# A change to a kernel

A Trainium2 kernel in raw Bass. Each change is traced through the code before it is run; then its result is given, and at the end why.

## The inputs

From the reference program:

~~~python
kernel_name = 'mk_adaln_d2_jaxref_r4_631f07'
~~~

The reference program's inputs, by name, type and shape:

~~~text
L0_attn_X: float32 [2, 2048, 256]
L0_attn_W_q: float32 [512, 256]
L0_attn_W_k: float32 [512, 256]
L0_attn_W_v: float32 [512, 256]
L0_attn_W_o: float32 [256, 512]
L0_attn_lambda_q1: float32 [16, 16]
L0_attn_lambda_k1: float32 [16, 16]
L0_attn_lambda_q2: float32 [16, 16]
L0_attn_lambda_k2: float32 [16, 16]
L0_attn_rms_scale: float32 [32]
L0_ffn_wg: float32 [256, 8]
L0_ffn_w1: float32 [8, 256, 512]
L0_ffn_w3: float32 [8, 256, 512]
L0_ffn_w2: float32 [8, 512, 256]
L0_c: float32 [2, 256]
L0_wmod: float32 [256, 1536]
L1_attn_wq: float32 [256, 256]
L1_attn_bq: float32 [256]
L1_attn_wk: float32 [256, 256]
L1_attn_bk: float32 [256]
L1_attn_wv: float32 [256, 256]
L1_attn_bv: float32 [256]
L1_attn_wo: float32 [256, 256]
L1_attn_bo: float32 [256]
L1_ffn_wg: float32 [256, 8]
L1_ffn_w1: float32 [8, 256, 1024]
L1_ffn_w2: float32 [8, 1024, 256]
L1_c: float32 [2, 256]
L1_wmod: float32 [256, 1536]
~~~

## The kernel

This version passes the check below. Parts that the changes do not touch are left out, as marked.

~~~python
from contextlib import ExitStack
import concourse.bass as bass
from concourse import mybir
F32 = mybir.dt.float32
BF16 = mybir.dt.bfloat16
I32 = mybir.dt.int32
ALU = mybir.AluOpType
ACT = mybir.ActivationFunctionType
AX = mybir.AxisListType
ds = bass.ds
P = 128
B, N, D = 2, 2048, 256
# ... lines 13 to 15 left out
GROUP = 512
GT = GROUP // P
NG = N // GROUP
H = 16
DV = 32
DH = 16
DQ = H * DV
NE = 8
CAP0, CAP1 = 1024, 512
HID0, HID1 = 512, 1024
BIG = 1.0e30
LN_EPS = 1e-5
DEN_EPS = 1e-6
LAMBDA_INIT = 0.8
CONSTS = {}
# ... lines 31 to 37 stand in the diff
def constants(np):
    c = np.zeros((P, N_CONSTS), np.float32)
    def put(name, value):
        a, b = CONSTS[name]
        c[:, a:b] = value
    p, m = np.arange(P)[:, None], np.arange(P)[None, :]
    put("ident", p == m)
    put("ones", 1.0)
    put("before", p < m)
    put("upto", p <= m)
    put("mask_q", np.where(m > p, -BIG, 0.0))
    put("mask_k", np.where(p > m, -BIG, 0.0))
    put("iota", m)
    put("part", p)
    put("headof", p // DH == np.arange(NE)[None, :])
    put("blockdiag", np.repeat(p // DH == np.arange(NE)[None, :], 17, axis=1))
# ... lines 54 to 60 stand in the diff
    engine.sem_inc(passed, 1)
class Counted:
    def __init__(self, engine, sem, base=0):
        self.engine, self.sem, self.base, self.n = engine, sem, base, 0
    def then(self, instruction):
        self.n += 1
        instruction.then_inc(self.sem, 1)
        self.engine.wait_ge(self.sem, self.base + self.n)
    def then_apart(self, instruction, passed):
        self.n += 1
        instruction.then_inc(self.sem, 1)
        wait_apart(self.engine, self.sem, self.base + self.n, passed)
class Core:
    def __init__(self, nc, ctx):
        self.nc, self.ctx = nc, ctx
        sb = self.sb
# ... lines 77 to 83 stand in the diff
        self.passed = ctx.enter_context(nc.semaphore("passed"))
    def sb(self, name, shape, dtype):
        return self.ctx.enter_context(self.nc.sbuf_tensor(name, shape, dtype))
    def c(self, name):
        a, b = CONSTS[name]
        return self.consts[:, a:b]
GATE_A, SHIFT_B, SCALE_B, GATE_B = range(4)
class stage(ExitStack):
# ... lines 92 to 94 left out
    def sb(self, n, shape, dtype):
        return self.enter_context(self.nc.sbuf_tensor(f"{self.name}_{n}", shape, dtype))
    def ps(self, n, shape, dtype=F32):
        return self.enter_context(self.nc.psum_tensor(f"{self.name}_{n}", shape, dtype))
    def sem(self, n):
        self.sems.append(self.enter_context(self.nc.semaphore(f"{self.name}_{n}")))
        return self.sems[-1]
# ... lines 102 to 104 left out
    def clear(self):
        with self.nc.Block() as block:
            @block.gpsimd
            def _(pool):
                for sem in self.sems:
                    pool.sem_clear(sem)
def setup(nc, core, X, consts, cT, wmod):
    with stage(nc, "setup") as s:
# ... lines 113 to 121 left out
        x_in, small_in, w_in, c_exp, steps, silu_ok, row_ok, row_used, pre_ok = (
            s.sem(n) for n in ("x_in", "small_in", "w_in", "c_exp_ok", "setup_steps", "silu_ok", "row_ok",
                               "row_used", "pre_ok"))
        block = s.engines()
        units = [(layer, b, half) for layer in range(2) for b in range(B) for half in range(2)]
        @block.sync
        def _(sp):
# ... lines 129 to 133 left out
            sp.dma_start(core.x[:], X.rearrange("b (t p) d -> p (b t) d", p=P)).then_inc(x_in, 16)
            sp.wait_ge(x_in, 16)
        @block.scalar
        def _(act):
            act.wait_ge(small_in, 48)
            act.activation(e[:], c[:], ACT.Exp, scale=-1.0).then_inc(c_exp, 1)
        @block.vector
        def _(dve):
# ... lines 142 to 148 stand in the diff
            link(dve.reciprocal(e[:], e[:]))
            link(dve.tensor_tensor(silu[:], c[:], e[:], ALU.mult))
            flat = silu[:].rearrange("p l k b -> p (l k b)")
            dve.tensor_copy(wide[:].rearrange("p l k b m -> p (l k b) m"),
                            flat.unsqueeze(2).broadcast_to([P, 2 * DC * B, P])).then_inc(silu_ok, 1)
            dve.wait_ge(pre_ok, 1)
            dve.tensor_copy(core.pre[:, :, 0:DC], ps_pre[:, :, 0:DC])
            dve.tensor_scalar(core.pre[:, :, DC:], ps_pre[:, :, DC:], 1.0, None, ALU.add)
            for n, (layer, b, half) in enumerate(units):
                dve.wait_ge(row_ok, n + 1)
                psum, row = ps_row[n % 4], core.rows[:, layer, b]
                at = 0 if half == 0 else D
                link(dve.tensor_scalar(sign[:], psum[:, at:at + D], 0.0, 2.0, ALU.is_ge, ALU.mult))
# ... lines 162 to 190 left out
        last = dve.bn_stats(stats[:, j], core.x[:, ds(g * GT + j, 1), :])
    chain.then_apart(last, core.passed)
    for j in range(GT):
        last = dve.bn_aggr(mv[:, j], stats[:, j])
# ... lines 195 to 203 left out
        last = dve.tensor_scalar(normed[:, j:j + 1, :], core.x[:, ds(g * GT + j, 1), :], mv[:, j, 0:1],
                                 rstd[:, j:j + 1], ALU.subtract, ALU.mult)
# ... lines 206 to 209 left out
        last = (b + 1) * NG - 1
# ... lines 211 to 213 left out
def project0(nc, core, wT, qk_parts, v_rows):
    with stage(nc, "project0") as s:
# ... lines 216 to 221 left out
        SLOTS = 4
# ... lines 223 to 226 left out
        RING = 6
        ps_o = [s.ps(f"ps_o{i}", [P, GROUP]) for i in range(RING)]
        QK = 2 * DQ // P
# ... lines 230 to 234 left out
        stored = [s.sem(f"stored{i}") for i in range(SLOTS)]
        v_stored = s.sem("v_stored")
        block = s.engines()
# ... lines 238 to 261 left out
        def _(act):
# ... lines 263 to 265 left out
            def step(b, g, next_b, after):
# ... lines 267 to 271 left out
                for o in range(QK + 1):
# ... lines 273 to 276 left out
                    if o > 0:
                        slot = (o - 1) % SLOTS
# ... lines 279 to 285 left out
        def _(pool):
            pool.sem_inc(parts_ok, SLOTS)
            def step(b, g, next_b, after):
                for o in range(QK):
                    pool.wait_ge(mid_ok, g * QK + o + 1)
                    pool.tensor_tensor(parts[:, o % SLOTS, 2], rest[:, o % SLOTS], parts[:, o % SLOTS, 1],
                                       ALU.subtract).then_inc(parts_ok, 1)
            run_ahead(pool, step)
        @block.vector
        def _(dve):
# ... lines 296 to 300 left out
            def step(b, g, next_b, after):
                for o in range(QK):
                    dve.wait_ge(hi_ok, g * QK + o + 1)
                    dve.wait_ge(parts_ok, g * QK + o + 1)
# ... lines 305 to 309 left out
                for j in range(GT):
                    o = QK + j
                    dve.wait_ge(out_ok, g * OUTS + o + 2)
                    dve.tensor_copy(v[:, j], ps_o[o % RING][:]).then_inc(out_used, 1)
# ... lines 314 to 316 left out
        def _(pe):
            pe.sem_inc(out_ok, 1)
            pe.wait_ge(w_in, 48)
            def turn(g):
# ... lines 321 to 326 left out
            def step(b, g, next_b, after):
                pe.wait_ge(hT_ok, (g + 1) * DC)
                for o in range(OUTS):
# ... lines 330 to 337 left out
                    for k in range(DC):
# ... lines 339 to 341 left out
                        else:
                            j = o - QK
                            last = pe.matmul(ps_o[o % RING][:], hT[:, k, j * P:(j + 1) * P], w[:, 2, k],
                                             start=(k == 0), stop=(k == DC - 1))
                    last.then_inc(out_ok, 1)
            turn(0)
            run_ahead(pe, step)
STRIPS = ((0, 0), (1, 1), (2, 0), (0, 1), (0, 2), (1, 0))
RUNS = (((0, 0, 3), (3, 0, 1), (4, 0, 2)), ((0, 0, 2), (2, 0, 3), (5, 0, 1)))
assert all([strip[which] for strip in STRIPS] == [part + n for _, part, count in RUNS[which] for n in range(count)]
           for which in range(2))
STACK = len(STRIPS) * DH
WITH_MAX = STACK + 3
HEADS = B * H
Q_TILES = N // GROUP
# ... lines 357 to 363 stand in the diff
    return isinstance(head, int) and head == 0
STACKS = 3
class Head:
    def __init__(self, i, n):
# ... lines 368 to 401 stand in the diff
            return max(0, kb * P - tq * GROUP)
        def width(m):
            a, jq, c = MAXIMA[m]
            return min(GROUP, (jq + 1) * P - c * GROUP)
        def maxima_at(k, alone):
            if alone:
                return range(len(MAXIMA)) if k == 0 else ()
            if not FIRST_MAX <= k < LAST_MAX:
                return ()
            work = [2 * GROUP + left(m) for m in range(FIRST_MAX, LAST_MAX)]
            before, at = sum(work[:k - FIRST_MAX]), work[k - FIRST_MAX]
            return range(before * len(MAXIMA) // sum(work), (before + at) * len(MAXIMA) // sum(work))
        def ends(k, after):
            for turn, end in enumerate(LAST):
                if end + after == k:
                    return turn, False
                if end + after == k + N_STEPS:
                    return turn, True
            return None
# ... lines 421 to 432 left out
        def _(sp):
            def load(to):
                nx = to.n if isinstance(to.n, int) else sp.snap(to.n)
                for which, stack in ((0, qs[to.at]), (1, ks[to.at])):
                    for strip, part, count in RUNS[which]:
                        sp.dma_start(stack[strip * DH:(strip + count) * DH].rearrange("p a t -> p (a t)"),
                                     qk_parts[part:part + count, which, ds(nx, 1)].rearrange(
                                         "s n (d a) t -> s (n d) (a t)", a=2)).then_inc(loaded[to.at], 16)
                sp.dma_start(vh[to.at][:], v_rows[:, ds(nx, 1)].rearrange("(k p) n e -> p k (n e)", p=P))\
                    .then_inc(loaded[to.at], 16)
            def step(head, after, later):
                if head is None:
                    load(after)
                if later is not None:
                    if head is not None and not is_first(head.n):
                        wait_apart(sp, score_ok, head.n * 2 * N_STEPS, core.passed)
                        wait_apart(sp, values_ok, head.n * N_STEPS, core.passed)
                    load(later)
                for turn in range(Q_TILES):
                    if head is not None and not (is_first(head.n) and turn == 0):
                        store(head.n, turn)
                if after is not None:
                    wait_apart(sp, parts_ok, after.n + 1, core.passed)
                    for part in range(3):
                        sp.dma_start(qs[after.at][STACK + part:STACK + part + 1].rearrange(
                            "p a (j t) -> p (a j) t", t=P), max_parts[:, part]).then_inc(parts_in, 16)
                else:
                    store(head.n + 1, 0)
            def store(head, turn):
# ... lines 462 to 480 stand in the diff
                if head is not None:
                    for k in range(1, N_STEPS, 2):
                        pool.wait_ge(values_ok, head.n * N_STEPS + k + 1)
                        to, lo = (k - 1) % RING_P, left(k)
                        pool.tensor_tensor(probs[:, to, :, lo:], probs[:, to, :, lo:], probs[:, k % RING_P, :, lo:],
                                           ALU.add).then_inc(pair_ok, 1)
# ... lines 487 to 544 stand in the diff
                        dve.tensor_reduce(neg_max[:], chunk_max[:].rearrange("p a j c -> p (a j) c"), AX.X, ALU.max,
                                          negate=True).then_inc(neg_ok, 1)
                        chain = Counted(dve, steps, after * 2)
                        m = len(MAXIMA)
                        psum = ps_m[m % RING_M][0:2 * K_TILES, 0:P]
                        dve.wait_ge(max_ok, after * N_MAX + m + 1)
                        dve.wait_ge(parts_in, (after + 1) * 48)
                        chain.then(dve.tensor_copy(max_parts[:, 0], psum))
                        dve.tensor_tensor(max_rest[:], psum, max_parts[:, 0], ALU.subtract).then_inc(max_used, 1)
                        dve.wait_ge(max_used, after * N_MAX + m + 1 + RING_M)
# ... lines 555 to 581 stand in the diff
                lo, n = left(k), 2 * k + a
                psum = ps_s[n % RING_S]
                if n >= RING_S:
                    pe.wait_ge(prob_ok, head * 2 * N_STEPS + n - RING_S + 1)
                elif not is_first(head):
                    pe.wait_ge(prob_ok, head * 2 * N_STEPS - (n == 0))
                diagonal = kb * P >= tq * GROUP
                last = pe.matmul(psum[:, lo:], ks[at][0:WITH_MAX, a, kb * P:(kb + 1) * P],
                                 qs[at][0:WITH_MAX, a, tq * GROUP + lo:(tq + 1) * GROUP], start=True,
                                 stop=not diagonal)
# ... lines 592 to 640 stand in the diff
                pe.wait_ge(max_used, after * N_MAX + m + 1)
                pe.transpose(ps_m[m % RING_M][0:2 * K_TILES, 0:P], neg_max[:], core.c("ident")).then_inc(max_ok, 1)
            def step(at_head, next_head, later):
                if at_head is None:
                    pe.wait_ge(loaded[0], LOADS * 16)
                    maxima(0, 0, range(len(MAXIMA)))
                    turn_maxima(0)
                    return
                head, at = at_head.n, at_head.at
                after, other = (None, None) if next_head is None else (next_head.n, next_head.at)
                if is_first(head):
                    pe.wait_ge(parts_in, (head + 2) * 48)
                    for n in range(RING_S):
                        score(head, at, n // 2, n % 2)
                score(head, at, 1, 1)
                for k in range(0, N_STEPS, 2):
                    items = [] if after is None else [*maxima_at(k, False), *maxima_at(k + 1, False)]
# ... lines 658 to 689 stand in the diff
        lam_in = s.sb("lam_in", [P, 4, H, DH], F32)
        lam_two = s.sb("lam_two", [P, 2, H], F32)
        lam = s.sb("lam", [P, H], F32)
# ... lines 693 to 699 stand in the diff
        gate = s.sb("gate", [P, B * NG // 2, D], F32)
        square = s.sb("square", [P, GT, H, DV], F32)
        mean = [s.sb(f"mean_sq{i}", [P, GT, H], F32) for i in range(2)]
        oT_sb = s.sb("oT_sb", [P, 2, DQ // P, P], F32)
        gated = s.sb("gated", [P, 2, D], F32)
        ps_h = [s.ps(f"ps_h{i}", [P, H, 2, DV]) for i in range(2)]
        ps_l = s.ps("ps_l", [P, GT, H, 2])
        ps_t = s.ps("ps_t3", [P, DQ // P, P])
# ... lines 708 to 710 left out
        (w_in, lam_prod, lam_exp, lam_ok, w_ok, recip_ok, steps, l_steps, turned_l, turned_h, two_ok, sub_ok, square_ok,
         mean_ok, root_ok, o_ok, turned_o, oT_ok, y_ok, x_ok) = (s.sem(n) for n in names)
        loaded = [s.sem(f"loaded{i}") for i in range(2)]
        block = s.engines()
# ... lines 715 to 724 left out
        def _(sp):
            for n, a in enumerate(lambdas):
                sp.dma_start(lam_in[:, n], a.rearrange("h d -> (h d)").partition_broadcast(P)
                             .rearrange("p (h d) -> p h d", h=H)).then_inc(w_in, 16)
# ... lines 729 to 732 left out
            def step(b, g, i, at):
                start = sp.snap(i * 2 * GROUP + at * GROUP)
                wait_apart(sp, turned_h, g * GT + 1, core.passed)
# ... lines 736 to 746 left out
        def _(act):
            act.wait_ge(lam_prod, 1)
            act.activation(lam_two[:], lam_two[:], ACT.Exp).then_inc(lam_exp, 1)
            def step(now, after, at, pair):
# ... lines 751 to 754 left out
                for j in range(GT):
                    act.wait_ge(y_ok, now * GT + j + 1)
                    act.wait_ge(turned_o, now * GT + j + 1)
                    act.activation(oT_sb[:, j % 2], ps_t[:], ACT.Copy).then_inc(oT_ok, 1)
# ... lines 759 to 772 left out
        def _(dve):
# ... lines 774 to 778 left out
            dve.tensor_reduce(lam_two[:, 1], lam_in[:, 2], AX.X, ALU.add).then_inc(lam_prod, 1)
# ... lines 780 to 788 left out
            def squares_of(after, j, at):
                dve.wait_ge(square_ok, after * GT + j + 1)
                dve.tensor_reduce(mean[at][:, j], square[:, j], AX.X, ALU.add).then_inc(steps, 1)
            def norm(now, at):
                dve.wait_ge(steps, (now + 1) * GT)
                dve.tensor_scalar(mean[at][:], mean[at][:], 1.0 / DV, LN_EPS, ALU.mult, ALU.add).then_inc(mean_ok, 1)
# ... lines 795 to 797 left out
                for j in range(GT):
                    dve.tensor_tensor(o[at][:, j], o[at][:, j], mean[at][:, j].unsqueeze(2)
                                      .broadcast_to([P, H, DV]), ALU.mult).then_inc(o_ok, 1)
            def invert_totals(after):
                dve.wait_ge(turned_l, after + 1)
                dve.reciprocal(recip[:], ps_l[:]).then_inc(l_steps, 1)
                dve.wait_ge(l_steps, 2 * after + 1)
                dve.tensor_tensor(recip[:, :, :, 1], recip[:, :, :, 1],
                                  lam[:].unsqueeze(1).broadcast_to([P, GT, H]), ALU.mult).then_inc(l_steps, 1)
                dve.wait_ge(l_steps, 2 * after + 2)
            def normalise(after, j):
                dve.wait_ge(turned_h, after * GT + j + 2 + GT)
                dve.tensor_tensor(two[:, j].rearrange("p h a d -> p (h a) d"),
                                  ps_h[j % 2][:].rearrange("p h a d -> p (h a) d"),
                                  recip[:, j].rearrange("p h a -> p (h a)").unsqueeze(2)
                                  .broadcast_to([P, 2 * H, DV]), ALU.mult).then_inc(two_ok, 1)
            def add(now, j, pair):
                t = now * GT + j
                dve.wait_ge(y_ok, t + 3)
                dve.tensor_tensor(gated[:, j % 2].unsqueeze(1), ps_y[j % 2][:].unsqueeze(1),
                                  gate[:, ds(pair, 1), :], ALU.mult).then_inc(x_ok, 1)
# ... lines 819 to 821 left out
            def step(now, after, at, pair):
# ... lines 823 to 827 left out
                for j in range(GT):
                    if after is not None and j + 1 < GT:
                        normalise(after, j + 1)
                    if now is not None:
                        add(now, j, pair)
# ... lines 833 to 835 left out
            dve.wait_ge(x_ok, B * NG * GT * 2 + 4)
        @block.tensor
        def _(pe):
            pe.sem_inc(turned_h, GT + 1)
            pe.wait_ge(w_ok, 1)
            pe.sem_inc(y_ok, 2)
            def turn_totals(after, place, pair):
# ... lines 843 to 849 stand in the diff
                for r in range(ROWS):
                    last = pe.transpose(ps_h[j % 2][:, 2 * r:2 * r + 2].rearrange("p h a d -> p (h a d)"),
                                        heads[place][:, r, j * P:(j + 1) * P], core.c("ident"))
                last.then_inc(turned_h, 1)
            def turn_back(now, j, at):
                pe.wait_ge(o_ok, now * GT + j + 1)
                for k in range(DQ // P):
                    last = pe.transpose(ps_t[:, k], o[at][:, j, 4 * k:4 * k + 4].rearrange("p h d -> p (h d)"),
                                        core.c("ident"))
                last.then_inc(turned_o, 1)
            def step(now, after, at, pair):
                if after is not None:
                    turn_totals(after, 1 - at, pair + at)
# ... lines 863 to 880 left out
def gates(nc, core, layer, wg, h_rows, scores):
    with stage(nc, f"gates{layer}") as s:
# ... lines 883 to 894 left out
        (w_in, steps, var_ok, std_ok, h_ok, turned, hT_ok, logits_ok, soft, exp_ok,
         scores_out) = (s.sem(n) for n in names)
        stored = [s.sem(f"stored{i}") for i in range(2)]
        block = s.engines()
# ... lines 899 to 906 left out
        def _(sp):
            sp.dma_start(w[:], wg.rearrange("(k p) n -> p k n", p=P)).then_inc(w_in, 16)
            sp.wait_ge(w_in, 16)
            for at in range(2):
                sp.sem_inc(stored[at], 16)
# ... lines 912 to 992 left out
def prefix(dve, pe_done, chain, mask, ps_in, ps_all, sums, out):
    dve.wait_ge(*pe_done)
    chain.then(dve.tensor_copy(sums[0][:], ps_all[:]))
    now, width = 0, 1
    while width < T:
# ... lines 998 to 1000 left out
        now, width = 1 - now, 2 * width
# ... lines 1002 to 1005 left out
def listing0(nc, core, place, slots):
    chunks = CAP0 // P
    with stage(nc, "list0") as s:
# ... lines 1009 to 1016 left out
        zeros = s.sb("zeros", [P, P], BF16)
        tokens = s.sb("tokens", [P, NE, chunks], F32)
        ps = s.ps("ps_list", [P, NE, 2, chunks])
        steps, marks_ok, zero_ok, low_ok, low_used, done = (s.sem(n) for n in (
            "steps", "marks_ok", "zero_ok", "low_ok", "low_used", "done"))
        block = s.engines()
# ... lines 1023 to 1065 left out
def route0(nc, core, scores, place):
    TOP_BIT = 29
    ROUNDS = (TOP_BIT + 1) // 2
    with stage(nc, "route0") as s:
# ... lines 1070 to 1073 left out
        add = s.sb("add", [P, NE], I32)
# ... lines 1075 to 1080 left out
        sums = [s.sb(f"sums{i}", [P, T, NE], F32) for i in range(2)]
# ... lines 1082 to 1088 left out
        block = s.engines()
# ... lines 1090 to 1146 left out
class Unit:
    def __init__(self, pair, n, per):
        if isinstance(pair, int):
            pair, n = pair + n // (2 * per), n % (2 * per)
        self.pair = pair + 1 if n >= 2 * per else pair
        self.u = pair * (2 * per) + n
        self.e = pair * 2 + n // per
        self.part, self.at = n % per, n // per % 2
# ... lines 1155 to 1162 left out
def experts0(nc, core, h_rows, slots, w1, w3, w2, added):
    CH = CAP0 // P
    UC = GT
    MC = HID0 // P
    UNITS = 2 * NE
    with stage(nc, "experts0") as s:
# ... lines 1169 to 1171 left out
        rows = [s.sb(f"gathered{i}", [P, UC, D + NE], F32) for i in range(2)]
        score = [s.sb(f"score{i}", [P, UC, 1], F32) for i in range(2)]
# ... lines 1174 to 1178 left out
        zeros = s.sb("zeros", [P, 4, D], F32)
# ... lines 1180 to 1189 left out
        block = s.engines()
# ... lines 1191 to 1304 left out
def project1(nc, core, added, wq, wk, wv, bq, bk, bv, qT, kT, v):
    with stage(nc, "project1") as s:
# ... lines 1307 to 1318 left out
        QK = 2 * DC
        VO = GT // 2
        ps_o = [s.ps(f"ps_o{i}", [P, GROUP]) for i in range(QK + VO)]
# ... lines 1322 to 1326 left out
        block = s.engines()
# ... lines 1328 to 1365 left out
        def _(pool):
            pool.sem_inc(sum_ok, QK)
            def step(b, g, next_b, after):
                for o in range(QK):
                    to = (qT, kT)[o // DC]
# ... lines 1371 to 1405 left out
        def _(pe):
            pe.sem_inc(out_ok, 1)
            pe.wait_ge(w_in, 6 * 16)
            def turn(g):
# ... lines 1410 to 1435 left out
def linear1(nc, core, wo, bo, qT, kT, v):
    CHUNKS = N // P
    G4 = H // 4
    HG = DC
    with stage(nc, "linear1") as s:
# ... lines 1441 to 1445 left out
        masked = [s.sb(f"masked{i}", [P, HG, NE, P], F32) for i in range(2)]
# ... lines 1447 to 1451 left out
        oT = s.sb("oT", [P, DC, P], F32)
        y = s.sb("y", [P, D], F32)
        zeros = s.sb("zeros", [P, 2 * NE * 32], BF16)
# ... lines 1455 to 1458 left out
        ps_o = ps_tok[:, 0:DC * P // 32].rearrange("p (k n) e -> p k (n e)", k=DC)
# ... lines 1460 to 1465 left out
        block = s.engines()
# ... lines 1467 to 1486 left out
        def _(pool):
            pool.sem_inc(x_ok, 1)
            pool.wait_ge(ready, 1)
            def step(b, old, now, new, newer, at):
                if new is not None:
                    other = 1 - at
# ... lines 1493 to 1518 left out
        def _(dve):
# ... lines 1520 to 1524 left out
            def first(b):
# ... lines 1526 to 1563 left out
        def _(pe):
# ... lines 1565 to 1569 left out
            def first(b):
# ... lines 1571 to 1573 left out
            def step(b, old, now, new, newer, at):
# ... lines 1575 to 1582 left out
                if now is not None:
                    pe.wait_ge(masked_ok, (now + 1) * HG)
                    pe.wait_ge(state_ok, now + (b + 1))
                    for g4 in range(G4):
                        hg, half = g4 // 2, g4 % 2
                        pe.matmul(ps_out[:, g4:g4 + 1], state[:, hg, 4 * half:4 * half + 4].rearrange("p h e -> p (h e)"),
                                  qT[:, hg:hg + 1, ds(now * P, P)], start=True, stop=False, skip_group_check=True)
                        for n in range(4):
                            h = 4 * g4 + n
                            last = pe.matmul(ps_out[32 * n:32 * n + 32, g4], vp[at][:, h], masked[at][:, hg, h % NE],
                                             start=False, stop=(n == 3), tile_position=(0, 32 * n),
                                             skip_group_check=True)
# ... lines 1595 to 1629 left out
def route1(nc, core, scores, source, weight):
    with stage(nc, "route1") as s:
        most = s.sb("most", [P, T], F32)
        other = s.sb("other", [P, T, NE], F32)
        mask = s.sb("mask", [P, T, NE], F32)
        sums = [s.sb(f"sums{i}", [P, T, NE], F32) for i in range(2)]
        row = s.sb("row", [P, T], F32)
# ... lines 1637 to 1640 left out
        block = s.engines()
# ... lines 1642 to 1672 left out
def listing1(nc, core, source, slots):
    COLS = NE * CAP1 // P
    PART = T // 4
    with stage(nc, "list1") as s:
# ... lines 1677 to 1685 left out
        ps = s.ps("ps_list", [P, 2, COLS])
        steps, marks_ok, low_ok, done = (s.sem(n) for n in ("steps", "marks_ok", "low_ok", "done"))
        block = s.engines()
# ... lines 1689 to 1719 left out
def experts1(nc, core, h_rows, slots, w1, w2, outputs):
    CH = CAP1 // P
    MC = HID1 // P
    RING = 4
    with stage(nc, "experts1") as s:
# ... lines 1725 to 1727 left out
        rows = [s.sb(f"gathered{i}", [P, CH, D], F32) for i in range(2)]
# ... lines 1729 to 1731 left out
        zeros = s.sb("zeros", [1, D], F32)
# ... lines 1733 to 1737 left out
        (zero_ok, zero_out, index_ok, turned, xT_ok, up_ok, hid_ok, relu_ok, down_ok, out_ok) = (
            s.sem(n) for n in names)
        w_in = [s.sem(f"w_in{i}") for i in range(2)]
        gathered = [s.sem(f"gathered{i}") for i in range(2)]
        stored = [s.sem(f"stored{i}") for i in range(2)]
        block = s.engines()
# ... lines 1744 to 1810 left out
        def _(pe):
            pe.sem_inc(turned, 2)
            def step(now, after):
# ... lines 1814 to 1830 left out
                if now is not None:
                    pe.wait_ge(hid_ok, (now.u + 1) * (MC // 2))
                    pe.wait_ge(relu_ok, (now.u + 1) * (MC // 2))
                    for n in range(2):
                        pe.wait_ge(out_ok, now.u * 2 + n + 1)
# ... lines 1836 to 1841 left out
def finish(nc, core, outputs, source, weight, result):
    HALF = 4
    RING = 2 * HALF
    with stage(nc, "finish") as s:
        index = [s.sb(f"index{i}", [P, HALF], I32) for i in range(2)]
        rows = [s.sb(f"rows{i}", [P, 1, D], F32) for i in range(RING)]
        gated = s.sb("gated", [P, RING, 1, D], F32)
        index_ok, gated_ok, x_ok, out = (s.sem(n) for n in ("index_ok", "gated_ok", "x_ok", "out"))
        gathered = [s.sem(f"gathered{i}") for i in range(RING)]
        block = s.engines()
        PAIRS = T // B // RING
# ... lines 1853 to 1857 left out
        def _(pool):
            def step(b, i):
                for half in range(2):
                    wait_apart(pool, gated_ok, i * RING + (half + 1) * HALF, core.passed)
                    pool.tensor_copy(index[half][:], source[:, ds(i * RING + half * HALF, HALF)]).then_inc(index_ok, 1)
                    wait_apart(pool, index_ok, i * 2 + (half + 1), core.passed)
                    for n in range(HALF):
                        pool.indirect_dma_start(rows[half * HALF + n][:, 0], None, outputs,
                                                bass.IndirectOffsetOnAxis(ap=index[half][:, n:n + 1], axis=0))\
                            .then_inc(gathered[half * HALF + n], 16)
# ... lines 1868 to 1883 left out
        def _(sp):
            view = result.rearrange("b (t p) d -> p (b t) d", p=P)
            def step(b, i):
                for half in range(2):
                    tile = sp.snap(i * RING + half * HALF)
                    wait_apart(sp, x_ok, i * RING + (half + 1) * HALF, core.passed)
                    sp.dma_start(view[:, ds(tile, HALF)], core.x[:, ds(tile, HALF)]).then_inc(out, 16)
            run(sp, step)
            sp.wait_ge(out, B * PAIRS * 2 * 16)
def program(nc, X, consts, cT0, wmod0, cT1, wmod1, wq0, wk0, wv0, wo0, lq1, lk1, lq2, lk2, rms_scale, wg0, e_w1,
            e_w3, e_w2, wq1, bq1, wk1, bk1, wv1, bv1, wo1, bo1, wg1, f_w1, f_w2, result):
# ... lines 1895 to 1901 stand in the diff
    outputs = nc.dram_tensor("experts1_out", (S + 1, D), F32, kind="Internal").ap()
    with ExitStack() as ctx:
        core = Core(nc, ctx)
        setup(nc, core, X, consts, (cT0, cT1), (wmod0, wmod1))
        project0(nc, core, (wq0, wk0, wv0), qk_parts, v_rows)
        attention0(nc, core, qk_parts, v_rows, oT, sums)
        attention0_out(nc, core, oT, sums, (lq1, lk1, lq2, lk2), rms_scale, wo0)
# ... lines 1909 to 1929 left out
def kernel(**inputs):
# ... lines 1931 to 1957 left out
    done = run_bass_kernel_spmd(nc, [{f"in_{name}": a for name, a in arrays.items()}], core_ids=[0])
    return done.results[0]["result"]
~~~

## The check

Each version is built for the chip and then run in the instruction-level simulator with its race detector on. The run must end, and the outputs must be finite and agree with the reference within bounds. A version can fail by a data race, a semaphore race, a deadlock, NaN or inf, wrong values, a read of memory that it has not written, or a refusal by the build. The simulator fills memory that was never written with NaN and refuses most reads of bytes that still belong to an earlier tile.

## Change 1, to the kernel above

~~~diff
--- before.py
+++ after.py
@@ -31,7 +31,7 @@
 _at = 0
 for _name, _width in (("ident", P), ("ones", P), ("before", P), ("upto", P), ("mask_q", P), ("mask_k", P),
                       ("iota", P), ("part", 1), ("headof", NE), ("blockdiag", NE * 17), ("tile_of", T * NE),
-                      ("expert", NE), ("expert_base", NE), ("fold", 2 * H)):
+                      ("expert", NE), ("expert_base", NE)):
     CONSTS[_name] = (_at, _at + _width)
     _at += _width
 N_CONSTS = _at
@@ -54,7 +54,6 @@
     put("tile_of", np.repeat(np.arange(T), NE)[None, :])
     put("expert", np.arange(NE)[None, :])
     put("expert_base", np.arange(NE)[None, :] * CAP1)
-    put("fold", (p < 4 * H) & (p // 4 * 2 + p % 2 == np.arange(2 * H)[None, :]))
     return c
 def wait_apart(engine, sem, value, passed):
     engine.wait_ge(sem, value)
@@ -77,7 +76,6 @@
         self.x = sb("x", [P, T, D], F32)
         self.consts = sb("consts", [P, N_CONSTS], F32)
         self.ident_bf = sb("ident_bf", [P, P], BF16)
-        self.mask_q_bf = sb("mask_q_bf", [P, P], BF16)
         self.mask_k_bf = sb("mask_k_bf", [P, P], BF16)
         self.pre = sb("pre", [P, 2, 2 * DC, B], F32)
         self.rows = sb("rows", [P, 2, B, 4, D], F32)
@@ -142,7 +140,6 @@
             link = Counted(dve, steps).then
             dve.wait_ge(small_in, 48)
             dve.tensor_copy(core.ident_bf[:], core.c("ident"))
-            dve.tensor_copy(core.mask_q_bf[:], core.c("mask_q"))
             dve.tensor_copy(core.mask_k_bf[:], core.c("mask_k"))
             dve.wait_ge(c_exp, 1)
             link(dve.tensor_scalar(e[:], e[:], 1.0, None, ALU.add))
@@ -357,7 +354,8 @@
 K_TILES = N // P
 TURNS = tuple(range(Q_TILES))
 STEPS = [(turn, tq, kb) for turn, tq in enumerate(TURNS) for kb in range(GT * (tq + 1))]
-QUAD = 4
+PAIR = 2
+BLOCKS = GROUP // P // 2
 MAXIMA = [(a, jq, c) for a in range(2) for jq in range(K_TILES) for c in range(jq // GT + 1)]
 FIRST_MAX, LAST_MAX, TURN_MAX = 2, 32, 32
 def is_first(head):
@@ -368,34 +366,31 @@
         self.n, self.at, self.round = STACKS * i + n, n % STACKS, i + n // STACKS
 def attention0(nc, core, qk_parts, v_rows, oT, sums):
     with stage(nc, "attention0") as s:
-        RING_P, RING_S, RING_M, RING_O = 2 * QUAD, 3, 3, 2
+        RING_P, RING_S, RING_M, RING_O = 8, 3, 3, 2
         qs = [s.sb(f"q_stack{i}", [P, 2, N], BF16) for i in range(STACKS)]
         ks = [s.sb(f"k_stack{i}", [P, 2, N], BF16) for i in range(STACKS)]
         vh = [s.sb(f"v_head{i}", [P, K_TILES, DV], F32) for i in range(STACKS)]
         probs = s.sb("probs", [P, RING_P, 2, GROUP], F32)
-        odd = s.sb("odd_sb", [2 * DV, RING_O, GROUP], F32)
-        out = s.sb("out_sb", [2 * DV, RING_O, GROUP], F32)
-        total = s.sb("total_sb", [P, RING_O, GROUP], F32)
-        zeros = s.sb("zeros", [P, P + GROUP], BF16)
+        results = s.sb("results_sb", [P, RING_O, 2, BLOCKS, P], F32)
+        mask_wide = s.sb("mask_wide", [P, GROUP], F32)
         chunk_max = s.sb("chunk_max", [P, 2, K_TILES, Q_TILES], F32)
         neg_max = s.sb("neg_max", [P, 2 * K_TILES], F32)
         max_parts = s.sb("max_parts", [2 * K_TILES, 3, P], BF16)
         max_rest = s.sb("max_rest", [2 * K_TILES, P], F32)
         ps_s = [s.ps(f"ps_s{i}", [P, GROUP]) for i in range(RING_S)]
         ps_m = [s.ps(f"ps_m{i}", [P, GROUP]) for i in range(RING_M)]
-        ps_o = s.ps("ps_o", [P, GROUP])
-        ps_l = s.ps("ps_l", [P, GROUP])
+        ps_o = [s.ps(f"ps_o{i}", [P, 2, BLOCKS, P]) for i in range(RING_O)]
         names = ("ready", "score_ok", "prob_ok", "values_ok", "pair_ok", "ones_ok", "max_ok", "max_used", "steps",
-                 "neg_ok", "parts_ok", "parts_in", "odd_ok", "l_taken", "out_ok")
+                 "neg_ok", "parts_ok", "parts_in", "taken")
         (ready, score_ok, prob_ok, values_ok, pair_ok, ones_ok, max_ok, max_used, steps, neg_ok, parts_ok,
-         parts_in, odd_ok, l_taken, out_ok) = (s.sem(n) for n in names)
+         parts_in, taken) = (s.sem(n) for n in names)
         loaded = [s.sem(f"loaded{i}") for i in range(STACKS)]
-        out_stored = [s.sem(f"out_stored{i}") for i in range(RING_O)]
-        total_stored = [s.sem(f"total_stored{i}") for i in range(RING_O)]
+        stored = [s.sem(f"stored{i}") for i in range(RING_O)]
         block = s.engines()
         N_STEPS, N_MAX = len(STEPS), len(MAXIMA) + 1
         LOADS = len(RUNS[0]) + len(RUNS[1]) + 1
-        QUADS = N_STEPS // QUAD
+        PAIRS = N_STEPS // PAIR
+        STORES = 2 * 2
         LAST = [k for k, (_, tq, kb) in enumerate(STEPS) if kb == GT * (tq + 1) - 1]
         def left(k):
             _, tq, kb = STEPS[k]
@@ -462,19 +457,20 @@
                 tile, slot = TURNS[turn - 1], (turn - 1) % RING_O
                 h = head - 1 if turn == 0 else head
                 h = h if isinstance(h, int) else sp.snap(h)
-                for done, stored, to, results in ((out_ok, out_stored, oT, out[:, slot]),
-                                                  (l_taken, total_stored, sums, total[0:P:DV, slot])):
-                    wait_apart(sp, done, head * Q_TILES + turn + 1, core.passed)
-                    sp.dma_start(to[ds(h, 1), :, tile * GROUP:(tile + 1) * GROUP].rearrange("n e t -> (n e) t"),
-                                 results).then_inc(stored[slot], 16)
+                wait_apart(sp, taken, head * Q_TILES + turn + RING_O, core.passed)
+                for half in range(2):
+                    rows = slice(half * 2 * DV, (half + 1) * 2 * DV)
+                    sp.dma_start(oT[ds(h, 1), :, tile * GROUP:(tile + 1) * GROUP].rearrange(
+                        "n e (u v t) -> v (n e) u t", v=2, t=P)[half], results[rows, slot, 0]).then_inc(stored[slot], 16)
+                    sp.dma_start(sums[ds(h, 1), :, tile * GROUP:(tile + 1) * GROUP].rearrange(
+                        "n e (u v t) -> v (n e) u t", v=2, t=P)[half],
+                        results[half * 2 * DV:(half + 1) * 2 * DV:DV, slot, 1]).then_inc(stored[slot], 16)
             for slot in range(RING_O):
-                sp.sem_inc(out_stored[slot], 16)
-                sp.sem_inc(total_stored[slot], 16)
+                sp.sem_inc(stored[slot], STORES * 16)
             sp.sem_inc(parts_in, 48)
             run(sp, step)
             for slot in range(RING_O):
-                sp.wait_ge(out_stored[slot], 16 * (1 + HEADS * Q_TILES // RING_O))
-                sp.wait_ge(total_stored[slot], 16 * (1 + HEADS * Q_TILES // RING_O))
+                sp.wait_ge(stored[slot], STORES * 16 * (1 + HEADS * Q_TILES // RING_O))
         @block.gpsimd
         def _(pool):
             def step(head, after, later):
@@ -487,58 +483,54 @@
             run(pool, step)
         @block.scalar
         def _(act):
-            act.sem_inc(l_taken, 1)
-            def take_values(head, turn):
-                slot = turn % RING_O
-                if not (is_first(head) and turn < RING_O):
-                    act.wait_ge(out_ok, head * Q_TILES + turn)
-                act.wait_ge(values_ok, head * N_STEPS + LAST[turn] + 1)
-                act.activation(odd[:, slot], ps_o[2 * DV:], ACT.Copy).then_inc(odd_ok, 1)
-            def take_total(head, turn):
+            act.sem_inc(taken, RING_O)
+            def take(head, turn):
                 slot = turn % RING_O
                 if isinstance(head, int):
-                    act.wait_ge(total_stored[slot], ((head * Q_TILES + turn) // RING_O + 1) * 16)
+                    act.wait_ge(stored[slot], ((head * Q_TILES + turn) // RING_O + 1) * (STORES * 16))
                 else:
-                    act.wait_ge(total_stored[slot], (head * (Q_TILES // RING_O) + turn // RING_O + 1) * 16)
-                act.wait_ge(ones_ok, head * QUADS + (LAST[turn] + 1) // QUAD + 2)
-                act.activation(total[:, slot], ps_l[:], ACT.Copy).then_inc(l_taken, 1)
+                    act.wait_ge(stored[slot], (head * (Q_TILES // RING_O) + turn // RING_O + 1) * (STORES * 16))
+                act.wait_ge(values_ok, head * N_STEPS + LAST[turn] + 1)
+                act.wait_ge(ones_ok, head * PAIRS + (LAST[turn] + 1) // PAIR + RING_P // PAIR)
+                act.activation(results[:, slot], ps_o[slot][:], ACT.Copy).then_inc(taken, 1)
             def step(at_head, after, later):
                 if at_head is None:
                     return
                 head = at_head.n
                 for k in range(N_STEPS):
-                    ended = ends(k, 2)
-                    if ended and not (ended[1] and is_first(head)):
-                        take_values(head - 1 if ended[1] else head, ended[0])
-                    ended = ends(k, QUAD + 1)
-                    if ended and not (ended[1] and is_first(head)):
-                        take_total(head - 1 if ended[1] else head, ended[0])
                     for a in range(2):
+                        ended = ends(k, 4)
+                        if a == 1 and ended and not (ended[1] and is_first(head)):
+                            take(head - 1 if ended[1] else head, ended[0])
                         act.wait_ge(score_ok, head * 2 * N_STEPS + 2 * k + a + 1)
-                        if k % QUAD == 0 and a == 0:
-                            act.wait_ge(ones_ok, head * QUADS + k // QUAD + 1)
+                        if k % PAIR == 0 and a == 0:
+                            act.wait_ge(ones_ok, head * PAIRS + k // PAIR + 1)
                         act.activation(probs[:, k % RING_P, a, left(k):], ps_s[(2 * k + a) % RING_S][:, left(k):],
                                        ACT.Exp, scale=float(DH) ** -0.5).then_inc(prob_ok, 1)
                 if after is None:
-                    take_values(head, Q_TILES - 1)
-                    take_total(head, Q_TILES - 1)
+                    take(head, Q_TILES - 1)
             run(act, step)
         @block.vector
         def _(dve):
             for i in range(STACKS):
                 dve.memset(ks[i][STACK:P], 1.0)
                 dve.memset(qs[i][STACK:P], 0.0)
-            dve.memset(zeros[:], 0.0)
+            dve.memset(mask_wide[:, 0:GROUP - P], 0.0)
+            dve.tensor_copy(mask_wide[:, GROUP - P:], core.c("mask_q"))
             dve.memset(chunk_max[:], -3.0e38).then_inc(ready, 1)
             dve.sem_inc(max_used, RING_M)
-            dve.sem_inc(out_ok, 1)
             dve.wait_ge(ready, 1)
             def maxima(after, items):
                 for m in items:
                     a, jq, c = MAXIMA[m]
-                    dve.wait_ge(max_ok, after * N_MAX + m + 1)
-                    last = dve.tensor_reduce(chunk_max[:, a, jq, c:c + 1], ps_m[m % RING_M][:, 0:width(m)], AX.X,
-                                             ALU.max)
+                    w, to = width(m), chunk_max[:, a, jq, c:c + 1]
+                    if c == jq // GT:
+                        wait_apart(dve, max_ok, after * N_MAX + m + 1, core.passed)
+                        last = dve.tensor_tensor_reduce(ps_m[m % RING_M][:, 0:w], ps_m[m % RING_M][:, 0:w],
+                                                        mask_wide[:, GROUP - w:], 1.0, -3.0e38, ALU.add, ALU.max, to)
+                    else:
+                        dve.wait_ge(max_ok, after * N_MAX + m + 1)
+                        last = dve.tensor_reduce(to, ps_m[m % RING_M][:, 0:w], AX.X, ALU.max)
                     last.then_inc(max_used, 1)
                     if m == len(MAXIMA) - 1:
                         dve.wait_ge(max_used, after * N_MAX + m + 1 + RING_M)
@@ -555,27 +547,15 @@
                         chain.then(dve.tensor_copy(max_parts[:, 1], max_rest[:]))
                         dve.tensor_tensor(max_parts[:, 2], max_rest[:], max_parts[:, 1], ALU.subtract)\
                             .then_inc(parts_ok, 1)
-            def add_halves(head, turn):
-                slot = turn % RING_O
-                dve.wait_ge(odd_ok, head * Q_TILES + turn + 1)
-                dve.wait_ge(out_stored[slot], (head * Q_TILES // RING_O + turn // RING_O + 1) * 16
-                            if isinstance(head, int) else (head * (Q_TILES // RING_O) + turn // RING_O + 1) * 16)
-                dve.tensor_tensor(out[:, slot], ps_o[0:2 * DV], odd[:, slot], ALU.add).then_inc(out_ok, 1)
             def step(at_head, next_head, later):
-                head = None if at_head is None else at_head.n
-                after = None if next_head is None else next_head.n
+                if next_head is None:
+                    return
                 for k in range(N_STEPS):
-                    ended = ends(k, 1)
-                    if head is not None and ended and not (ended[1] and is_first(head)):
-                        add_halves(head - 1 if ended[1] else head, ended[0])
-                    if after is not None:
-                        maxima(after, maxima_at(k, head is None))
-                if head is not None and after is None:
-                    add_halves(head, Q_TILES - 1)
+                    maxima(next_head.n, maxima_at(k, at_head is None))
             run(dve, step)
         @block.tensor
         def _(pe):
-            pe.sem_inc(ones_ok, 2)
+            pe.sem_inc(ones_ok, RING_P // PAIR)
             pe.wait_ge(ready, 1)
             def score(head, at, k, a):
                 _, tq, kb = STEPS[k]
@@ -592,49 +572,43 @@
                 if diagonal:
                     last = pe.matmul(psum[:, lo:lo + P], core.ident_bf[:], core.mask_k_bf[:], start=False, stop=True)
                 last.then_inc(score_ok, 1)
-            def clear(psum):
-                pe.matmul(psum[:], zeros[:, 0:P], zeros[:, P:], start=True, stop=False)
+            def strips(k):
+                first = left(k) // P
+                for half in range(2):
+                    block = (first - half + 1) // 2
+                    if block < BLOCKS:
+                        for a in range(2):
+                            yield (half * 2 + a) * DV, half, a, block
+            def halves(k, a, half, block):
+                return probs[:, k % RING_P, a].rearrange("p (u v t) -> p u v t", v=2, t=P)[:, block:, half]
             def values(head, at, k):
                 turn, tq, kb = STEPS[k]
-                pe.wait_ge(prob_ok, head * 2 * N_STEPS + 2 * k + 4)
+                psum = ps_o[turn % RING_O]
+                if kb % PAIR == 0:
+                    pe.wait_ge(prob_ok, head * 2 * N_STEPS + 2 * k + 4)
                 if kb == 0:
-                    pe.wait_ge(out_ok, head * Q_TILES + turn + 1)
-                    if tq == 0:
-                        clear(ps_o)
-                for n in range(2):
-                    for a in range(2):
-                        strip, lo = (n * 2 + a) * DV, left(k + n)
-                        last = pe.matmul(ps_o[strip:strip + DV, lo:], vh[at][:, kb + n],
-                                         probs[:, (k + n) % RING_P, a, lo:], start=tq > 0 and kb == 0,
-                                         stop=kb == GT * (tq + 1) - 2, tile_position=(0, strip))
-                last.then_inc(values_ok, 2)
-            def ones(head, quad):
-                turn, tq, kb = STEPS[quad * QUAD]
-                pe.wait_ge(pair_ok, head * (N_STEPS // 2) + (quad + 1) * (QUAD // 2))
-                if kb == 0:
-                    pe.wait_ge(l_taken, head * Q_TILES + turn + 1)
-                    if tq == 0:
-                        clear(ps_l)
-                for pair in range(QUAD // 2):
-                    k = quad * QUAD + 2 * pair
-                    for a in range(2):
-                        strip = (2 * pair + a) * DV
-                        last = pe.matmul(ps_l[strip:strip + DV, left(k):], core.c("ones")[:, 0:DV],
-                                         probs[:, k % RING_P, a, left(k):], start=tq > 0 and kb == 0,
-                                         stop=kb == GT * tq, tile_position=(0, strip))
+                    pe.wait_ge(taken, head * Q_TILES + turn + 1)
+                for strip, half, a, block in strips(k):
+                    last = pe.matmul(psum[strip:strip + DV, 0, block:], vh[at][:, kb], halves(k, a, half, block),
+                                     start=kb == 0, stop=False, tile_position=(0, strip), skip_group_check=True)
+                last.then_inc(values_ok, 1)
+            def ones(head, pair):
+                k = pair * PAIR
+                turn, tq, kb = STEPS[k]
+                psum = ps_o[turn % RING_O]
+                pe.wait_ge(pair_ok, head * PAIRS + pair + 1)
+                for strip, half, a, block in strips(k):
+                    last = pe.matmul(psum[strip:strip + DV, 1, block:], core.c("ones")[:, 0:DV],
+                                     halves(k, a, half, block), start=False, stop=kb == GT * (tq + 1) - PAIR,
+                                     tile_position=(0, strip), skip_group_check=True)
                 last.then_inc(ones_ok, 1)
             def maxima(after, at, items):
                 for m in items:
                     a, jq, c = MAXIMA[m]
                     w = width(m)
-                    diagonal = c == jq // GT
                     pe.wait_ge(max_used, after * N_MAX + m + 1)
-                    last = pe.matmul(ps_m[m % RING_M][:, 0:w], qs[at][0:STACK, a, jq * P:(jq + 1) * P],
-                                     ks[at][0:STACK, a, c * GROUP:c * GROUP + w], start=True, stop=not diagonal)
-                    if diagonal:
-                        last = pe.matmul(ps_m[m % RING_M][:, w - P:w], core.ident_bf[:], core.mask_q_bf[:],
-                                         start=False, stop=True)
-                    last.then_inc(max_ok, 1)
+                    pe.matmul(ps_m[m % RING_M][:, 0:w], qs[at][0:STACK, a, jq * P:(jq + 1) * P],
+                              ks[at][0:STACK, a, c * GROUP:c * GROUP + w], start=True, stop=True).then_inc(max_ok, 1)
             def turn_maxima(after):
                 m = len(MAXIMA)
                 pe.wait_ge(neg_ok, after + 1)
@@ -658,32 +632,32 @@
                     if after is not None and k == FIRST_MAX:
                         pe.wait_ge(loaded[other], (next_head.round + 1) * (LOADS * 16))
                     more = k + 2 < N_STEPS
+                    third = -(-len(items) // 3)
                     if more:
                         score(head, at, k + 2, 0)
+                        maxima(after, other, items[:third])
                         score(head, at, k + 2, 1)
-                    third = -(-len(items) // 3)
-                    maxima(after, other, items[:third])
-                    if more:
+                        maxima(after, other, items[third:2 * third])
                         score(head, at, k + 3, 0)
                     elif after is not None:
                         pe.wait_ge(parts_in, (after + 2) * 48)
                         score(after, other, 0, 0)
                     values(head, at, k)
-                    if not more and after is not None:
+                    values(head, at, k + 1)
+                    if k > 0:
+                        ones(head, k // PAIR - 1)
+                    elif not is_first(head):
+                        ones(head - 1, PAIRS - 1)
+                    if more:
+                        score(head, at, k + 3, 1)
+                    elif after is not None:
                         score(after, other, 0, 1)
                         score(after, other, 1, 0)
-                    maxima(after, other, items[third:2 * third])
-                    if more:
-                        score(head, at, k + 3, 1)
                     maxima(after, other, items[2 * third:])
-                    if k >= QUAD and k % QUAD == 0:
-                        ones(head, k // QUAD - 1)
-                    elif k == 0 and not is_first(head):
-                        ones(head - 1, QUADS - 1)
                     if after is not None and k == TURN_MAX:
                         turn_maxima(after)
                 if after is None:
-                    ones(head, QUADS - 1)
+                    ones(head, PAIRS - 1)
             run(pe, step)
 def attention0_out(nc, core, oT, sums, lambdas, rms_scale, woT):
     with stage(nc, "out0") as s:
@@ -693,7 +667,7 @@
         w = s.sb("wo0", [P, DQ // P, D], F32)
         scale = s.sb("rms_scale_sb", [P, 1], F32)
         heads = [s.sb(f"heads{i}", [P, 2 * DQ // P, GROUP], F32) for i in range(2)]
-        total = [s.sb(f"total{i}", [4 * H, GROUP], F32) for i in range(2)]
+        total = [s.sb(f"total{i}", [2 * H, GROUP], F32) for i in range(2)]
         recip = s.sb("recip", [P, GT, H, 2], F32)
         two = s.sb("two", [P, GT, H, 2, DV], F32)
         o = [s.sb(f"o{i}", [P, GT, H, DV], F32) for i in range(2)]
@@ -843,7 +817,7 @@
                 wait_apart(pe, loaded[place], pair * 32 + 32, core.passed)
                 for j in range(GT):
                     last = pe.matmul(ps_l[:, j].rearrange("p h a -> p (h a)"), total[place][:, j * P:(j + 1) * P],
-                                     core.c("fold")[0:4 * H], start=True, stop=True)
+                                     core.c("ident")[0:2 * H, 0:2 * H], start=True, stop=True)
                 last.then_inc(turned_l, 1)
             def turn(after, place, j):
                 pe.wait_ge(two_ok, after * GT + j + 1)
@@ -1895,7 +1869,7 @@
     qk_parts = nc.dram_tensor("qk_parts", (3, 2, HEADS, DV, N), BF16, kind="Internal").ap()
     v_rows = nc.dram_tensor("v_rows", (N, HEADS, DV), F32, kind="Internal").ap()
     oT = nc.dram_tensor("heads_out", (HEADS, 2 * DV, N), F32, kind="Internal").ap()
-    sums = nc.dram_tensor("exp_sums", (HEADS, 4, N), F32, kind="Internal").ap()
+    sums = nc.dram_tensor("exp_sums", (HEADS, 2, N), F32, kind="Internal").ap()
     h0_rows = nc.dram_tensor("h0_rows", (S, D + NE), F32, kind="Internal").ap()
     added = nc.dram_tensor("experts0_sum", (S, D), F32, kind="Internal").ap()
     h1_rows = nc.dram_tensor("h1_rows", (S, D), F32, kind="Internal").ap()
~~~

### Trace

1. Hunks in order.
- `CONSTS`, `constants`: "fold" goes.
- `Core`, `setup`: `mask_q_bf` and its copy go.
- Names: `QUAD` becomes `PAIR = 2`, `BLOCKS = 2`.
- `attention0` buffers: `odd`, `out`, `total`, `zeros` go; `results` and `mask_wide` come. `ps_o`, `ps_l` become `ps_o[2]`. `odd_ok`, `l_taken`, `out_ok` become `taken`; two lists of stored semaphores become one.
- SP `store`: four DMAs per turn.
- ACT: one `take` per turn.
- DVE: the mask moves into `tensor_tensor_reduce`; `add_halves` goes.
- PE: new strips in `values`, `ones`; no mask matmul; new issue order.
- `attention0_out`: `total` has 32 rows, and the fold becomes an identity. `sums` has 2 rows per head.

2. Constants and space. GT = 4, so turns have 4, 8, 12, 16 steps: N_STEPS = 40, PAIRS = 20, `LAST` = 3, 11, 23, 39, and each turn starts at an even k. Banks: 3 + 3 + 2 = 8, each `ps_o[i]` being 2·2·128·4 = 2048 bytes, exactly one bank. SBUF shrinks: 4096 + 2048 bytes replace 12288 + 1280.

3. Strip geometry. `strip = (half * 2 + a) * DV` gives 0, 32, 64, 96, one quadrant each. Column tile is 2u + half. With `first` = 0 both halves start at block 0. `first` = 1: half 0 at (1+1)//2 = 1 (tile 2), half 1 at 0 (tile 1). `first` = 2: both at 1 (tiles 2, 3). `first` = 3: half 0 gives 2 and is skipped, half 1 gives 1 (tile 3). These are exactly the tiles at or beyond `left(k)`. The moving operand is [128, n, 128] and the output [32, n, 128], so shapes agree.

4. Do values and ones, sharing a bank, clear each other's bits? Only `values` at kb = 0 has `start=kb == 0`. The Trainium skill's PSUM page says such a matmul clears the bits of the bank in the quadrants written, without touching data. The four strips lie in four quadrants. The first `ones` of the turn has `start=False`, finds its columns clear and overwrites; later ones add. Both kb = 0 and pair 0 have `left` = 0, so all 512 columns are written before any read. No other start hits that bank until turn + 2. `stop` is never set for values; the same page says last_mm has no observable effect, and `skip_group_check=True` is given.

5. Bank reuse. `values` at kb = 0 waits `taken >= head*4 + turn + 1`; ACT begins with `act.sem_inc(taken, RING_O)`, so for t = 4·head + turn there are t − 1 real takes: 0 to t − 2, the last on this bank. For t = 2, the value 3 means take 0 completed. ACT reads bank t%2 after `values_ok` at LAST + 1 and `ones_ok` at (LAST+1)/2 + 4, whose initial increment is 4. At turn 0 that is 6 = 4 + pairs 0 and 1. PE is then writing the other bank.

6. The probs ring. Exp at even k waits `ones_ok >= head*20 + k//2 + 1`: at k = 8 that is 5, so pair 0 (k = 0, 1) has been summed. `ones` waits `pair_ok`, so the pool's read of the odd slot is over too. The pool waits `values_ok` for k + 1 with k odd; each `values` now adds 1, so both reads precede the in-place add. Is odd k covered in `values`, which waits only `if kb % PAIR == 0`? The wait is 2k + 4 at even k, covering both steps and both a.

7. Hang at the takes? Act takes at k = 7, 15, 27, and k = 3 of the next head, before exp (k, 1). At k = 7 it needs ones pair 1, issued in PE iteration 4 after `values` 4 and 5, needing `prob_ok` 12, already met by exps to (5,1). Scores before it: (7,0), n = 14, needs 12 exps. `taken` needs 2, present from the start. At 27: ones pair 11 in iteration 24; `values(24)` needs `taken` 4, which take 1 at k = 15 gave; score (27,0), n = 54, needs 52 exps, up to (25,1). At 3 of a later head: `ones(head - 1, 19)` in iteration 0, needing exps to (1,1) and `taken` 4·head + 1, met by turn 2's take. The last head drains through `ones(head, PAIRS - 1)` and `take(head, Q_TILES - 1)`.

8. Head hand-over scores. Ring 3, 80 scores: n = 0 reuses 78's bank and waits head·80 − 1; n = 1, 2 wait head·80. They now come after both `values`, which need `prob_ok` 80 anyway. That order cannot block, since score (39,1) is issued in iteration 36.

9. Stores. SP waits `taken >= head*4 + turn + 2`, i.e. take t − 1, then sends four DMAs of 16 on `stored[slot]`. Can an incomplete group satisfy ACT's wait? ACT waits (t//2 + 1)·64, the full sum including the initial 64, and take t + 2 precedes the next group, so groups never overlap. Final: 64·65 = 4160 = 64 + 64 groups of 64. SP's chain of waits (take 2 at k = 27, then `parts_ok` near k = 32) precedes PE's need of `parts_in` at k = 38. Source rows half·64 + a·32 + e, [64, 2, 128], match `"... -> v (n e) u t"[half]`; sums take partitions half·64 and +32, [2, 2, 128].

10. Maxima. On the diagonal w = 128·(jq%4 + 1); `mask_wide[:, GROUP - w:]` has width w and its last 128 columns are mask_q, as the removed matmul had. Writers: memset columns 0:384, copy 384:512, both before the DVE wait on `ready`. Operands: one PSUM input, one SBUF, fp32 output in place in PSUM, which the skill's PSUM page permits VectorE. Sum near −1e30, finite. Completion increments `max_used`, which PE waits on before rewriting ps_m. Positional order (scale, scalar, op0, op1, accumulator) reads consistently, but the skill does not give the builder's signature; that remains the main unknown. PE skips two thirds of items when not `more`, but at k = 38 `maxima_at` is empty.

11. Removed waits. `out_ok` and `odd_ok` guarded buffers that are gone; `l_taken` and `total_stored` map to `taken` and `stored`. PE no longer reads `zeros`; `ready` still covers the stack memsets.

12. `attention0_out`. Sums rows are 2h + a, so `ident[0:32, 0:32]` yields 32 columns, matching H·2. The load into `total` is left out.

13. Forecast: every count closes. The riskiest access is the shared values/ones bank, closed by `start=kb == 0` per quadrant and the `taken` wait; remaining doubt rests on the `tensor_tensor_reduce` call. A pass is expected.

Verdict before the run: it passes the check (chance of passing: 80 in 100).

### Result

The version passed the check. It also gave the right result on a Trainium2 chip.

## Why change 1 passed

A near version failed with a data race:

~~~text
RaceCondition: Single-core race (core 0)
WRITE(attention0_masked) without proper synchronization with prior op WRITE(attention0_masked) which is DVE instruction #274, but this WRITE is only synchronized with DVE instructions through #273.
[cut]
~~~

From that version to this one:

~~~diff
--- before.py
+++ after.py
@@ -374,5 +374,4 @@
         results = s.sb("results_sb", [P, RING_O, 2, BLOCKS, P], F32)
         mask_wide = s.sb("mask_wide", [P, GROUP], F32)
-        masked = s.sb("masked", [P, GROUP], F32)
         chunk_max = s.sb("chunk_max", [P, 2, K_TILES, Q_TILES], F32)
         neg_max = s.sb("neg_max", [P, 2 * K_TILES], F32)
@@ -528,5 +527,5 @@
                     if c == jq // GT:
                         wait_apart(dve, max_ok, after * N_MAX + m + 1, core.passed)
-                        last = dve.tensor_tensor_reduce(masked[:, 0:w], ps_m[m % RING_M][:, 0:w],
+                        last = dve.tensor_tensor_reduce(ps_m[m % RING_M][:, 0:w], ps_m[m % RING_M][:, 0:w],
                                                         mask_wide[:, GROUP - w:], 1.0, -3.0e38, ALU.add, ALU.max, to)
                     else:
~~~

The easiest break was the vector output of the new diagonal maxima. `tensor_tensor_reduce` must write its elementwise result somewhere, although only `to` is used.

The near version wrote it to one `masked` buffer. `MAXIMA` opens with jq = 0 to 3, all diagonal, so successive items wrote overlapping columns, all from column 0, with no completion wait between them. The message shows it: WRITE against WRITE on `attention0_masked`, ordered through DVE #273 but not #274. The pair is likely two successive diagonal reduces; their items are not named.

The passing version writes back into `ps_m[m % RING_M][:, 0:w]`. That bank's previous vector access is item m − 3. PE waits `max_used >= after * N_MAX + m + 1`; with the initial `dve.sem_inc(max_used, RING_M)`, this needs m − 2 real increments within the first head, so items 0 to m − 3 are complete. PE then rewrites the bank, and DVE waits `max_ok`. Item m is therefore ordered after m − 3, the latest earlier reduce on its bank, and after all before that. For `masked` the same waits left items m − 1 and m − 2 unordered.

The deciding rule, that VectorE writes to the same bytes need proper synchronization between them, such as a completion wait, comes from the message. The Trainium skill's VectorE page measures stale same-engine reads after writes, not this case. Chip harm from the `masked` version is not run; no printed line reads `masked`.

The trace in hindsight. The forecast was right, and no step that it rests on is false. Two steps are loose. In step 8 the order "after both `values`" holds for n = 1 and 2 alone: `score(after, other, 0, 0)` still stands before both `values`. Step 11 says that `out_ok` guarded buffers that are gone, but it also held PE off `ps_o` at kb = 0; `taken` now carries that duty, as step 5 counts.

Step 10 decided it: the output is in place in PSUM and "Completion increments `max_used`, which PE waits on before rewriting ps_m". It gave only half the loop: the return leg through `max_ok` to DVE, and the distance of three items, went unstated, and write against write on the output was never asked. The last step put the main risk at the shared `ps_o` bank instead; its counts hold.

The result settles the doubt on the `tensor_tensor_reduce` call: the build accepts the argument order and the in-place PSUM output, and the values agree in simulator and on chip. Step 12 left the load into `total` unseen; the pass covers that too.

To carry over. When a vector instruction gains an elementwise output that is only scratch, find the previous write of those bytes and the semaphore chain that completes it: an output in a ring already handed back through another engine inherits that chain, a single new scratch buffer does not.
